# A change to a kernel

A Trainium2 kernel in raw Bass. Each change is traced through the code before it is run; then its result is given, and at the end why.

## The inputs

From the reference program:

~~~python
kernel_name = 'mk_xattn_ffn_d2_seqx_r8_913b9a'
~~~

The reference program's inputs, by name, type and shape:

~~~text
x: float32 [2, 256, 128]
ctx_1024: float32 [2, 512, 128]
mask_SxS2_ik0: int32 [256, 512]
L0_xattn_w_q: float32 [128, 128]
L0_xattn_b_q: float32 [128]
L0_xattn_w_k: float32 [128, 128]
L0_xattn_b_k: float32 [128]
L0_xattn_w_v: float32 [128, 128]
L0_xattn_b_v: float32 [128]
L0_xattn_w_out: float32 [128, 128]
L0_xattn_b_out: float32 [128]
L0_ffn_gate_w: float32 [16, 128]
L0_ffn_gate_bias: float32 [16]
L0_ffn_w1: float32 [16, 96, 128]
L0_ffn_w2: float32 [16, 128, 96]
L0_ffn_w3: float32 [16, 96, 128]
L0_ffn_ws1: float32 [96, 128]
L0_ffn_ws2: float32 [128, 96]
L0_ffn_ws3: float32 [96, 128]
L1_xattn_Wq: float32 [128, 128]
L1_xattn_bq: float32 [128]
L1_xattn_Wk: float32 [128, 128]
L1_xattn_bk: float32 [128]
L1_xattn_Wv: float32 [128, 128]
L1_xattn_bv: float32 [128]
L1_xattn_Wo: float32 [128, 128]
L1_xattn_bo: float32 [128]
L1_xattn_ln_g: float32 [128]
L1_xattn_ln_b: float32 [128]
L1_ffn_gate_w: float32 [128, 8]
L1_ffn_w1: float32 [8, 128, 256]
L1_ffn_b1: float32 [8, 256]
L1_ffn_ln1_g: float32 [8, 256]
L1_ffn_ln1_b: float32 [8, 256]
L1_ffn_w2: float32 [8, 256, 128]
L1_ffn_b2: float32 [8, 128]
L1_ffn_ln_g: float32 [128]
L1_ffn_ln_b: float32 [128]
~~~

## The kernel

This version passes the check below. Parts that the changes do not touch are left out, as marked.

~~~python
from contextlib import ExitStack
import numpy as np
import concourse.bass as bass
from concourse import mybir
F32, BF16, I32 = mybir.dt.float32, mybir.dt.bfloat16, mybir.dt.int32
ALU = mybir.AluOpType
ACT = mybir.ActivationFunctionType
AX = mybir.AxisListType
B, S, S2, D = 2, 256, 512, 128
H, DK = 16, 8
QT, KT = S // 128, S2 // 128
PARTS = 3
STACK = PARTS * PARTS * DK
MAX_ROW = 96
ROWS_K = MAX_ROW + PARTS
MG = 2
E0, I0 = 16, 96
T0 = E0 * I0 // 128
E1, H1 = 8, 256
GROUPS0 = 4
HG = 4
NG = H // HG
VW = 32
SCALE = float(DK) ** -0.5
EPS = 1e-5
MASKED = -float(2.0 ** 100)
LOWEST = -3.0e38
LAG = 5
BEGUN = 4
PV_LAG = LAG + HG
HEADS = B * H
ROW_NAMES = ["bv0", "bo0", "bv1", "bo1", "lnf_g", "lnf_b"]
COL_BK0, COL_BQ0, COL_BK1, COL_BQ1, COL_LNG, COL_LNB, COL_G1 = 0, 1, 2, 3, 4, 5, 6
COL_B1 = COL_G1 + 2 * E1
NCOLS = COL_B1 + 2 * E1
def attention_ffn_kernel(nc, x, ctxT, mask, maskT, attn_w, cols, rows, gate_bias, ties, ident,
                         gate0, gate1, wg0, wu0, wd0, wsd0, select0, wu1, bu1, wd1, bd1, out):
    ctx = ExitStack()
    with ctx:
        def sb(name, shape, dt=F32):
            return ctx.enter_context(nc.sbuf_tensor(name, shape, dt))
        def sem(name):
            return ctx.enter_context(nc.semaphore(name))
        k_bounce = [nc.dram_tensor(f"k_bounce{i}", [PARTS, 128, S2], BF16, kind="Internal").ap()
                    for i in range(4)]
        q_bounce = [nc.dram_tensor(f"q_bounce{i}", [PARTS, PARTS, 128, S], BF16, kind="Internal").ap()
                    for i in range(4)]
        x_sb = sb("x_sb", [128, B, QT, D])
        ctxT_sb = sb("ctxT_sb", [128, B, S2])
        probs = sb("probs", [128, 2 * HG, KT * S])
        mask_q = probs[:, 0, :].bitcast(I32).rearrange("p (t k) -> p t k", t=QT)
        mask_k = probs[:, 1, :].bitcast(I32).rearrange("p (t q) -> p t q", t=KT)
        experts_w = sb("experts_w", [128, 2 * (T0 * 128 + I0) + T0 * D])
        early = sb("early", [128, 4 * (2 * S2 + PARTS * S2 // 2)])
        shared_area = sb("shared_area", [128, T0 * 128])
        aw = sb("aw", [128, 2, 4, 128])
        W_K, W_Q, W_V, W_O = 0, 1, 2, 3
# ... lines 58 to 69 left out
        wsd0_sb = sb("wsd0_sb", [I0, D])
        sel_f = shared_area[0:PARTS * E0, :].rearrange("p (t r) -> p t r", t=T0)
        wu1_sb = experts_w[:, 0:E1 * H1].rearrange("p (e n) -> p e n", e=E1)
        bu1_sb = sb("bu1_sb", [128, E1 * H1 // 128])
        wd1_sb = experts_w[:, E1 * H1:2 * E1 * H1].rearrange("p (t d) -> p t d", t=2 * E1)
        bd1_sb = sb("bd1_sb", [E1, D])
        idb = sb("idb", [128, 128], BF16)
        sel = sb("sel", [PARTS * E0, T0, 128], BF16)
        bias_q = sb("bias_q", [128, QT, S2])
        bias_k = sb("bias_k", [128, KT, S], BF16)
        minus_half = sb("minus_half", [128, 4])
        ones_parts = sb("ones_parts", [PARTS, 128], BF16)
        minus_ones = sb("minus_ones", [PARTS, S2], BF16)
        zero_rows = sb("zero_rows", [MAX_ROW - STACK, S2], BF16)
        bu1_part = sb("bu1_part", [128, PARTS, E1 * H1 // 128], BF16)
        bu1_rest = sb("bu1_rest", [128, E1 * H1 // 128])
        bu1_rows = ctxT_sb[0:PARTS].rearrange("p b k -> p (b k)").bitcast(BF16)
        k_full = [early[:, i * S2:(i + 1) * S2] for i in range(4)]
        k_rest = [early[:, (4 + i) * S2:(5 + i) * S2] for i in range(4)]
        part_cols = PARTS * S2 // 2
        k_part = [early[:, 8 * S2 + i * part_cols:8 * S2 + (i + 1) * part_cols].bitcast(BF16)
                  .rearrange("p (a s) -> p a s", a=PARTS) for i in range(4)]
        q_rest = sb("q_rest", [128, S])
        q_part = [sb(f"q_part{b}", [128, PARTS, S], BF16) for b in range(B)]
        k_stack = sb("k_stack", [ROWS_K, B, H, S2], BF16)
        q_stack = sb("q_stack", [ROWS_K, B, H, S], BF16)
        v_ext = [sb(f"v_ext{l}", [128, B * KT, H * (DK + 1) + VW - DK - 1]) for l in range(2)]
        v_heads = [v[:, :, 0:H * (DK + 1)].rearrange("p t (h c) -> p t h c", h=H) for v in v_ext]
# ... lines 98 to 100 left out
        table = sb("table", [128, 4])
        discard = sb("discard", [128, QT, S2], BF16)
        o_sb = sb("o_sb", [128, 2, S])
        rden = sb("rden", [128, QT, HG])
# ... lines 105 to 126 left out
        r_gsum = sb("r_gsum", [128, QT, GROUPS0])
        r_ge, r_gt = [bias_q[:, t, 0:S2 // 2].bitcast(BF16).rearrange("p (t i j) -> p t i j", t=QT, i=E0)
                      for t in range(QT)]
        r_rank = sb("r_rank", [128, QT, E0])
# ... lines 131 to 138 left out
        def late(at, size, pattern, **kw):
            return early[:, at:at + size].rearrange(pattern, **kw)
# ... lines 141 to 153 left out
        bank = ctx.enter_context(nc.psum_tensor("bank", [128, 8, 512], F32))
        MISC, OUT = 7, 6
        ld = {n: sem(f"ld_{n}") for n in ("ctx0", "ctx1", "x", "aw0", "aw1", "col", "row", "ident", "mask",
                                          "router", "wg0", "wu0", "wd0", "sel", "wu1", "bu1", "wd1", "pad")}
        consts_ready = sem("consts_ready")
        half_ready = sem("half_ready")
        v_zeroed = [sem(f"v_zeroed{l}") for l in range(2)]
        ones_ready = sem("ones_ready")
        pad_ready = sem("pad_ready")
        mask_ready = sem("mask_ready")
        sel_ready = sem("sel_ready")
# ... lines 165 to 172 left out
        k_stacked = [sem(f"k_stacked{i}") for i in range(4)]
        first_stacked = sem("first_stacked")
        q_parts = [sem(f"q_parts{i}") for i in range(4)]
        q_written = [sem(f"q_written{i}") for i in range(4)]
        q_stacked = [sem(f"q_stacked{i}") for i in range(4)]
        v_proj = sem("v_proj")
# ... lines 179 to 221 left out
        def banks0(b, i):
            if b == 0:
                return (0, 4, 2)[i % 3], i - 3
            return (4, 2)[i % 2], PAIRS0 + i - 2 if i >= 2 else 4 + i
        @block.tensor
        def _(pe):
            mm = pe.matmul
            def misc(name):
                if use:
                    pe.wait_ge(misc_free, len(use))
                use[name] = len(use) + 1
            def k_projection(i):
                l, b = divmod(i, B)
                pe.wait_ge(ld[f"ctx{b}"], 16)
                pe.wait_ge(ld[f"aw{l}"], 16)
                mm(bank[:, i, :], aw[:, l, W_K, :], ctxT_sb[:, b, :], start=True, stop=True).then_inc(k_proj, 1)
            def v_projection(i, at):
                l, b = divmod(i, B)
                pe.wait_ge(ld[f"ctx{b}"], 16)
                pe.wait_ge(ld[f"aw{l}"], 16)
                if at == 3:
                    pe.wait_ge(k_evacuated, 4)
                for t in range(KT):
                    last = mm(bank[:, at, t * D:(t + 1) * D], ctxT_sb[:, b, t * 128:(t + 1) * 128],
                              aw[:, l, W_V, :], start=True, stop=True)
                last.then_inc(v_proj, 1)
            def transpose_tokens(n, b):
                if n == "a0":
                    pe.wait_ge(ld["ident"], 16)
                pe.wait_ge(normed[n], QT * (b + 1))
                misc(f"xT_{n}{b}")
                for t in range(QT):
                    last = pe.transpose(bank[:, MISC, t * 128:(t + 1) * 128], norm[n][b][:, t, :], idf[:, :])
                last.then_inc(misc_ready, 1)
            def q_projection(l, b):
                n = ("a0", "a1n")[l]
                pe.wait_ge(xT_ready[n], b + 1)
                misc(f"q{l}{b}")
                mm(bank[:, MISC, 0:S], aw[:, l, W_Q, :], xT[n][b][:, :], start=True, stop=True).then_inc(misc_ready, 1)
            def score_rows(n, qt):
                l, b, h = n // HEADS, n % HEADS // H, n % H
                if n == 0 and qt == 0:
                    pe.wait_ge(first_stacked, 16 * (PARTS + 1))
                    pe.wait_ge(k_evacuated, 2)
                if h == (HG if n < H else 0) and qt == 0:
                    pe.wait_ge(k_stacked[l * B + b], 16 * PARTS)
                    pe.wait_ge(q_stacked[l * B + b], 16)
                if n >= 1:
                    pe.wait_ge(max_done, 2 * (n - 1) + qt + 1)
                mm(bank[:, qt, :], q_stack[0:STACK, b, h, qt * 128:(qt + 1) * 128],
                   k_stack[0:STACK, b, h, :], start=True, stop=True).then_inc(for_max, 1)
            def max_transpose(g):
                pe.wait_ge(max_parts, g + 1)
                if g == 0:
                    pe.wait_ge(consts_ready, 1)
                misc(f"max{g}")
                o = bank[MAX_ROW:ROWS_K, MISC, 0:MG * S // 2].bitcast(BF16)
                for j in range(MG):
                    for t in range(QT):
                        at = j * S + t * 128
                        last = pe.transpose(o[:, at:at + 128], max_part[:, g % 2, j, t, :], idb[:, :])
                last.then_inc(misc_ready, 1)
            def score_cols(n, kts):
                l, b, h = n // HEADS, n % HEADS // H, n % H
                if kts[0] == 0:
                    if n % MG == 0:
                        pe.wait_ge(max_copied, n // MG + 1)
                    if n == 0:
                        pe.wait_ge(ld["pad"], 16 * 3)
                        pe.wait_ge(k_evacuated, 4)
                        pe.wait_ge(mask_ready, 2)
# ... lines 293 to 300 left out
                for kt in kts:
                    o = bank[:, at + kt // 2, kt % 2 * S:(kt % 2 + 1) * S]
                    last = mm(o, k_stack[:, b, h, kt * 128:(kt + 1) * 128], q_stack[:, b, h, :],
                              start=True, stop=(l == 1))
                    if l == 0:
# ... lines 306 to 308 left out
            def values(g, kt):
# ... lines 310 to 317 left out
                for j in range(HG):
                    h = g % NG * HG + j
                    last = mm(bank[VW * j:VW * (j + 1), OUT, 0:S], v_ext[l][:, b * KT + kt, h * (DK + 1):h * (DK + 1) + VW],
                              probs[:, (g * HG + j) % (2 * HG), kt * S:(kt + 1) * S],
                              start=(kt == 0), stop=(kt == KT - 1))
                if kt == KT - 1:
                    last.then_inc(pv_done, 1)
            def o_transpose(g):
                pe.wait_ge(o_copied, g + 1)
                misc(f"o{g}")
                for t in range(QT):
                    last = pe.transpose(bank[:, MISC, t * 128:(t + 1) * 128], o_sb[:, g % 2, t * 128:(t + 1) * 128], idf[:, :])
                last.then_inc(misc_ready, 1)
            def att_transpose(l, b):
                pe.wait_ge(att_done, NG * (l * B + b + 1))
                misc(f"attT{l}{b}")
                for t in range(QT):
                    last = pe.transpose(bank[:, MISC, t * 128:(t + 1) * 128], att[l][b][:, t, :], idf[:, :])
                last.then_inc(misc_ready, 1)
            def out_projection(l, b):
                pe.wait_ge(attT_done, l * B + b + 1)
                misc(f"out{l}{b}")
                for t in range(QT):
                    last = mm(bank[:, MISC, t * D:(t + 1) * D], attT[l][b][:, t * 128:(t + 1) * 128], aw[:, l, W_O, :],
                              start=True, stop=True)
                last.then_inc(misc_ready, 1)
            def gate_logits(l, b):
                n, e, w = (("f0", E0, g0_sb), ("f1", E1, g1_sb))[l]
                pe.wait_ge(xT_ready[n], b + 1)
                pe.wait_ge(ld["router"], 16 * 4)
                misc(f"gate{l}{b}")
                for t in range(QT):
                    last = mm(bank[:, MISC, t * e:(t + 1) * e], xT[n][b][:, t * 128:(t + 1) * 128], w[:, :],
                              start=True, stop=True)
                last.then_inc(misc_ready, 1)
            def combine_transpose(l, b):
                pe.wait_ge(combined[l], b + 1)
                misc(f"c{l}{b}")
                for t in range(QT):
                    if l == 0:
                        o = bank[0:PARTS * E0, MISC, 0:128].bitcast(BF16)
                        last = pe.transpose(o[:, t * 128:(t + 1) * 128], c_part[:, t].rearrange("p a e -> p (a e)"), idb[:, :])
                    else:
                        last = pe.transpose(bank[0:E1, MISC, t * 128:(t + 1) * 128], combine[1][b][:, t, :], idf[:, :])
                last.then_inc(misc_ready, 1)
            def bias_down1(b):
                pe.wait_ge(c_ready[1], b + 1)
                misc(f"b2{b}")
                for t in range(QT):
                    last = mm(bank[:, MISC, t * D:(t + 1) * D], cT1[b][:, t * 128:(t + 1) * 128], bd1_sb[:, :],
                              start=True, stop=True)
                last.then_inc(misc_ready, 1)
            def spread0(b, i):
                if i == 0:
                    pe.wait_ge(sel_ready, 1)
                    pe.wait_ge(c_ready[0], b + 1)
                misc(f"spread{b * PAIRS0 + i}")
                for j in range(2):
                    last = mm(bank[:, MISC, j * S:(j + 1) * S], sel[:, 2 * i + j, :], c_rows[b][:, :], start=True, stop=True)
                last.then_inc(misc_ready, 1)
            def up0(b, i):
# ... lines 379 to 397 left out
            def down0(b, i):
# ... lines 399 to 407 left out
                for j in range(1 if shared else 2):
                    w = wsd0_sb[:, :] if shared else wd0_sb[:, 2 * i + j, :]
                    for t in range(QT):
                        last = mm(bank[:, OUT, t * D:(t + 1) * D], hid0[0:m, u % 2, j, t * 128:(t + 1) * 128], w,
                                  start=(i == 0 and j == 0 and t == 0), stop=shared, skip_group_check=True)
                last.then_inc(down0_done, 1)
# ... lines 414 to 437 left out
                for e in range(2):
                    for half in range(2):
                        for t in range(QT):
                            at = half * S + t * 128
                            last = pe.transpose(bank[:, 4 + e, at:at + 128],
                                                hn1[:, w % 2, t, e, half * 128:(half + 1) * 128], idf[:, :])
                        last.then_inc(tr1_ready, 1)
            def down1(b, i):
                w = b * (E1 // 2) + i
                pe.wait_ge(gelu_done, 4 * (w + 1))
                if w == 0:
                    pe.wait_ge(o_copied, 2 * B * NG)
                    pe.wait_ge(ld["wd1"], 32)
                if w >= 1:
                    pe.wait_ge(acc_done, 4 * w)
                for e in range(2):
                    for t in range(QT):
                        for half in range(2):
                            last = mm(bank[:, OUT, (e * QT + t) * D:(e * QT + t + 1) * D],
                                      hid1[:, w % 2, 2 * e + half, t * 128:(t + 1) * 128],
                                      wd1_sb[:, 2 * (2 * i + e) + half, :], start=(half == 0), stop=(half == 1))
                last.then_inc(down1_done, 1)
            def attention(l, extra):
                for s in range(HEADS + PV_LAG):
                    n, m = l * HEADS + s, l * HEADS + s - LAG
                    if l * BEGUN <= s < HEADS:
                        score_rows(n, 0)
                    if 0 <= s - LAG < HEADS:
                        score_cols(m, range(0, KT // 2))
                    if l * BEGUN <= s < HEADS:
                        score_rows(n, 1)
                    if s % MG == 1 and 0 <= (s - 3) // MG < HEADS // MG:
                        max_transpose(l * HEADS // MG + (s - 3) // MG)
                    if 0 <= s - LAG < HEADS:
                        score_cols(m, range(KT // 2, KT))
                    if s % HG == (PV_LAG + 1) % HG and s >= PV_LAG + HG:
                        o_transpose(l * B * NG + (s - PV_LAG) // HG - 1)
                    if s >= PV_LAG:
                        values(l * B * NG + (s - PV_LAG) // HG, (s - PV_LAG) % HG)
                    for at, f in extra:
                        if at == s:
                            f()
            k_projection(0)
            transpose_tokens("a0", 0)
            q_projection(0, 0)
            k_projection(1)
            transpose_tokens("a0", 1)
            v_projection(0, 4)
            q_projection(0, 1)
            v_projection(1, 5)
            v_projection(2, OUT)
            k_projection(2)
            k_projection(3)
            v_projection(3, 3)
            attention(0, [
                (27, lambda: att_transpose(0, 0)),
                (28, lambda: out_projection(0, 0)),
                (30, lambda: transpose_tokens("f0", 0)),
                (31, lambda: gate_logits(0, 0)),
                (36, lambda: up0(0, 0)),
            ])
            up0(0, 1)
            o_transpose(B * NG - 1)
            up0(0, 2)
            combine_transpose(0, 0)
            spread0(0, 0)
            att_transpose(0, 1)
            spread0(0, 1)
            down0(0, 0)
            out_projection(0, 1)
            spread0(0, 2)
            down0(0, 1)
            spread0(0, 3)
            up0(0, 3)
            transpose_tokens("f0", 1)
            down0(0, 2)
            gate_logits(0, 1)
            spread0(0, 4)
            up0(0, 4)
            down0(0, 3)
            spread0(0, 5)
            up0(0, 5)
            down0(0, 4)
            up0(0, 6)
            down0(0, 5)
            up0(1, 0)
            down0(0, 6)
            combine_transpose(0, 1)
            spread0(1, 0)
            up0(1, 1)
            spread0(1, 1)
            down0(1, 0)
            transpose_tokens("a1n", 0)
            spread0(1, 2)
            up0(1, 2)
            down0(1, 1)
            q_projection(1, 0)
            spread0(1, 3)
            up0(1, 3)
            down0(1, 2)
            spread0(1, 4)
            up0(1, 4)
            down0(1, 3)
            spread0(1, 5)
            up0(1, 5)
            down0(1, 4)
# ... lines 544 to 596 left out
        def _(dve):
            steps = [0]
            def then(ins):
                steps[0] += 1
                ins.then_inc(dve_step, 1)
                dve.wait_ge(dve_step, steps[0])
            def noted(ins):
                steps[0] += 1
                ins.then_inc(dve_step, 1)
            tt, ts, copy = dve.tensor_tensor, dve.tensor_scalar, dve.tensor_copy
            def norm_stats(n, b, src):
                for t in range(QT):
                    (then if t == QT - 1 else noted)(dve.bn_stats(stats[:, t, :], src[:, t, :]))
                for t in range(QT):
                    dve.bn_aggr(mean_var[n, b][:, t, :], stats[:, t, :]).then_inc(var_ready[n], 1)
            def normalise(n, b, src):
                dve.wait_ge(rstd_ready[n], b + 1)
                for t in range(QT):
                    ins = ts(norm[n][b][:, t, :], src[:, t, :], mean_var[n, b][:, t, 0:1], rstd[n, b][:, t:t + 1],
                             ALU.subtract, ALU.mult)
                    if n in normed:
                        ins.then_inc(normed[n], 1)
                    else:
                        (then if t == QT - 1 else noted)(ins)
            def xT_copy(n, b):
                dve.wait_ge(misc_ready, use[f"xT_{n}{b}"])
                if n == "a1n":
                    then(ts(xT[n][b][:, :], bank[:, MISC, 0:S], col[:, COL_LNG:COL_LNG + 1],
                            col[:, COL_LNB:COL_LNB + 1], ALU.mult, ALU.add))
                else:
                    then(copy(xT[n][b][:, :], bank[:, MISC, 0:S]))
                dve.sem_inc(xT_ready[n], 1)
                dve.sem_inc(misc_free, 1)
            def q_split(l, b):
                i = l * B + b
                c = (COL_BQ0, COL_BQ1)[l]
                if l == 1:
                    dve.wait_ge(q_written[b], 16 * PARTS)
                dve.wait_ge(misc_ready, use[f"q{l}{b}"])
                then(ts(q_part[b][:, 0, :], bank[:, MISC, 0:S], col[:, c:c + 1], None, ALU.add))
                then(dve.scalar_tensor_tensor(out=q_rest[:, :], in0=bank[:, MISC, 0:S], scalar=col[:, c:c + 1],
                                              in1=q_part[b][:, 0, :], op0=ALU.add, op1=ALU.subtract))
                dve.sem_inc(misc_free, 1)
                then(copy(q_part[b][:, 1, :], q_rest[:, :]))
                tt(q_part[b][:, 2, :], q_rest[:, :], q_part[b][:, 1, :], ALU.subtract).then_inc(q_parts[i], 1)
            def v_copy(i, at):
                l, b = divmod(i, B)
                dve.wait_ge(v_proj, i + 1)
                dve.wait_ge(v_zeroed[l], 2)
                dve.wait_ge(ld["row"], 16)
                if i == 3:
                    dve.wait_ge(k_evacuated, 4)
                src = bank[:, at, :].rearrange("p (t h d) -> p t h d", t=KT, h=H)
                bias = row[:, ROW_NAMES.index(f"bv{l}"), :].rearrange("p (h d) -> p h d", h=H)
                for t in range(KT):
                    ins = tt(v_heads[l][:, b * KT + t, :, 0:DK], src[:, t], bias, ALU.add)
                    (then if t == KT - 1 else noted)(ins)
                dve.sem_inc(v_ready, 1)
# ... lines 655 to 670 left out
            def divide(g):
                l, b = g // (B * NG), g % (B * NG) // NG
                dve.wait_ge(misc_ready, use[f"o{g}"])
                src = bank[:, MISC, 0:S].rearrange("p (t j v) -> p t j v", t=QT, j=HG)
                then(dve.reciprocal(rden[:, :, :], src[:, :, :, DK]))
                o = att[l][b][:, :, g % NG * HG * DK:(g % NG + 1) * HG * DK].rearrange("p t (j d) -> p t j d", j=HG)
                then(tt(o, src[:, :, :, 0:DK], rden[:, :, :].unsqueeze(3).to_broadcast([128, QT, HG, DK]), ALU.mult))
                dve.sem_inc(att_done, 1)
                dve.sem_inc(misc_free, 1)
            def attT_copy(l, b):
                dve.wait_ge(misc_ready, use[f"attT{l}{b}"])
                then(copy(attT[l][b][:, :], bank[:, MISC, 0:S]))
                dve.sem_inc(attT_done, 1)
                dve.sem_inc(misc_free, 1)
            def add_attention(l, b):
                s = 2 * l
                dve.wait_ge(misc_ready, use[f"out{l}{b}"])
                dve.wait_ge(res_bias_ready[s], b + 1)
                r = res[s + 1][b]
                then(tt(r, bank[:, MISC, 0:S].rearrange("p (t d) -> p t d", t=QT), res_bias[s][b][:, :, :], ALU.add))
                dve.sem_inc(misc_free, 1)
                if s + 1 == 3:
                    dve.sem_inc(res_ready[3], 1)
                norm_stats(("f0", "f1")[l], b, r)
            def ranks(values, e, beats_ge, beats_gt):
                mine = values.unsqueeze(3).to_broadcast([128, QT, e, e])
                other = values.unsqueeze(2).to_broadcast([128, QT, e, e])
                ge, gt = beats_ge[:, :, 0:e, 0:e], beats_gt[:, :, 0:e, 0:e]
                noted(tt(ge, other, mine, ALU.is_ge))
# ... lines 700 to 707 left out
            def route0(b, part):
# ... lines 709 to 727 left out
                elif part == 1:
# ... lines 729 to 731 left out
                    for t in range(QT):
                        keep = r_keep[:, t, :].unsqueeze(2).to_broadcast([128, GROUPS0, E0 // GROUPS0])
                        ins = tt(v[:, t], v[:, t], keep, ALU.mult)
                        (then if t == QT - 1 else noted)(ins)
                    for t in range(QT):
                        drop = r_drop[:, t, :].unsqueeze(2).to_broadcast([128, GROUPS0, E0 // GROUPS0])
                        ins = tt(v[:, t], v[:, t], drop, ALU.add)
                        (then if t == QT - 1 else noted)(ins)
# ... lines 740 to 754 left out
            def c_copy(l, b):
                dve.wait_ge(misc_ready, use[f"c{l}{b}"])
                if l == 0:
                    then(copy(c_rows[b][:, :], bank[0:PARTS * E0, MISC, 0:128].bitcast(BF16)))
                else:
                    then(copy(cT1[b][:, :], bank[0:E1, MISC, 0:S]))
                dve.sem_inc(c_ready[l], 1)
                dve.sem_inc(misc_free, 1)
            def gate_shift1(b):
                dve.wait_ge(misc_ready, use[f"gate1{b}"])
                src = bank[:, MISC, 0:QT * E1].rearrange("p (t e) -> p t e", t=QT)
                then(dve.tensor_reduce(r_small[:, 0, :], src, AX.X, ALU.max))
                then(tt(r_score[:, :, 0:E1], src, r_small[:, 0, :].unsqueeze(2).to_broadcast([128, QT, E1]), ALU.subtract))
                dve.sem_inc(misc_free, 1)
                dve.sem_inc(gate_in, 1)
            def route1(b, part):
                e = r_exp[:, :, 0:E1]
                if part == 0:
                    dve.wait_ge(gate_exp[1], b + 1)
                    then(dve.tensor_reduce(r_small[:, 0, :], e, AX.X, ALU.add))
                    then(dve.reciprocal(r_small[:, 1, :], r_small[:, 0, :]))
                    then(tt(r_score[:, :, 0:E1], e, r_small[:, 1, :].unsqueeze(2).to_broadcast([128, QT, E1]), ALU.mult))
                    return
                ranks(r_score[:, :, 0:E1], E1, r_ge, r_gt)
# ... lines 779 to 782 left out
                then(dve.reciprocal(r_small[:, 1, :], r_small[:, 0, :]))
                tt(c[:, :, :], c[:, :, :], r_small[:, 1, :].unsqueeze(2).to_broadcast([128, QT, E1]), ALU.mult)\
                    .then_inc(combined[1], 1)
            def hidden0(b, i):
# ... lines 787 to 798 left out
            def add_experts0(b):
                dve.wait_ge(down0_done, (b + 1) * PAIRS0)
                for t in range(QT):
                    ins = tt(res[2][b][:, t, :], bank[:, OUT, t * D:(t + 1) * D], res[1][b][:, t, :], ALU.add)
                    ins.then_inc(res_ready[2], 1)
                dve.wait_ge(res_ready[2], QT * (b + 1))
                norm_stats("a1", b, res[2][b])
# ... lines 806 to 818 left out
            def normalise1(b, i):
                w = b * (E1 // 2) + i
                dve.wait_ge(rstd1_ready, w + 1)
                if w >= 2:
                    dve.wait_ge(tr1_ready, 4 * (w - 1))
                for e in range(2):
                    ts(hn1[:, w % 2, 0, e, :], bank[:, 2 * (w % 2), e * H1:(e + 1) * H1],
                       mv1[:, w % 2, e, 0:1], rs1[:, w % 2, e:e + 1], ALU.subtract, ALU.mult).then_inc(norm1_done[0], 1)
            def start_acc(b):
                dve.wait_ge(misc_ready, use[f"b2{b}"])
                then(tt(acc[b][:, :, :], bank[:, MISC, 0:S].rearrange("p (t d) -> p t d", t=QT), norm["f1"][b][:, :, :], ALU.add))
                dve.sem_inc(misc_free, 1)
            def accumulate1(b, i):
                w = b * (E1 // 2) + i
                dve.wait_ge(down1_done, w + 1)
                for e in range(2):
# ... lines 835 to 838 left out
                    for t in range(QT):
                        at = (e * QT + t) * D
                        dve.scalar_tensor_tensor(out=acc[b][:, t, :], in0=bank[:, OUT, at:at + D],
                                                 scalar=combine[1][b][:, t, 2 * i + e:2 * i + e + 1], in1=acc[b][:, t, :],
                                                 op0=ALU.mult, op1=ALU.add).then_inc(acc_done, 1)
            def last_stats(b):
                dve.wait_ge(acc_done, 4 * (E1 // 2) * (b + 1))
                norm_stats("out", b, acc[b])
            def finish(b):
                normalise("out", b, acc[b])
                g = row[:, ROW_NAMES.index("lnf_g"), :].unsqueeze(1).to_broadcast([128, QT, D])
                then(tt(norm["out"][b][:, :, :], norm["out"][b][:, :, :], g, ALU.mult))
                dve.wait_ge(res_bias_ready[3], b + 1)
                tt(result[:, b], norm["out"][b][:, :, :], res_bias[3][b][:, :, :], ALU.add).then_inc(stored_ready, 1)
            def attention(l, extra):
                for s in range(HEADS + PV_LAG):
                    n = l * HEADS + s
                    if s % HG == (PV_LAG + 2) % HG and s > PV_LAG + HG:
                        divide(l * B * NG + (s - PV_LAG) // HG - 1)
                    if l * BEGUN <= s < HEADS:
                        head_max(n, 0)
                    for at, f in extra:
                        if at == s - 0.5:
                            f()
                    if l * BEGUN <= s < HEADS:
                        head_max(n, 1)
                    for at, f in extra:
                        if at == s:
                            f()
            def first_k_rest():
                dve.wait_ge(ld["col"], 16)
                dve.wait_ge(k_evacuated, 1)
                dve.scalar_tensor_tensor(out=k_rest[0][:, :], in0=bank[:, 0, :], scalar=col[:, COL_BK0:COL_BK0 + 1],
                                         in1=k_part[0][:, 0, :], op0=ALU.add, op1=ALU.subtract).then_inc(k_rest_ready[0], 1)
            def first_k_third():
                dve.wait_ge(k_second, 1)
                tt(k_part[0][:, 2, :], k_rest[0][:, :], k_part[0][:, 1, :], ALU.subtract).then_inc(k_parts[0], 1)
            def bias_for_rows():
                dve.wait_ge(ld["mask"], 32)
                ts(bias_q[:, :, :], mask_q[:, :, :], 0.0, MASKED, ALU.is_equal, ALU.mult).then_inc(mask_ready, 1)
            def bias_for_cols():
                dve.wait_ge(ld["mask"], 32)
                ts(bias_k[:, :, :], mask_k[:, :, :], 0.0, MASKED, ALU.is_equal, ALU.mult).then_inc(mask_ready, 1)
            dve.wait_ge(ld["x"], 16)
            norm_stats("a0", 0, x_sb[:, 0])
            normalise("a0", 0, x_sb[:, 0])
            first_k_rest()
            xT_copy("a0", 0)
            first_k_third()
            q_split(0, 0)
            norm_stats("a0", 1, x_sb[:, 1])
            bias_for_rows()
            normalise("a0", 1, x_sb[:, 1])
            v_copy(0, 4)
            xT_copy("a0", 1)
            q_split(0, 1)
            attention(0, [
                (0, lambda: v_copy(3, 3)),
                (1, lambda: v_copy(1, 5)),
                (2, bias_for_cols),
                (3, lambda: v_copy(2, OUT)),
                (27.5, lambda: attT_copy(0, 0)),
                (28.5, lambda: add_attention(0, 0)),
                (29.5, lambda: normalise("f0", 0, res[1][0])),
                (30.5, lambda: xT_copy("f0", 0)),
                (32, lambda: route0(0, 0)),
                (33, lambda: route0(0, 1)),
                (35, lambda: route0(0, 2)),
                (36, lambda: route0(0, 3)),
            ])
            divide(B * NG - 1)
            c_copy(0, 0)
            hidden0(0, 0)
            attT_copy(0, 1)
            hidden0(0, 1)
            add_attention(0, 1)
            hidden0(0, 2)
            normalise("f0", 1, res[1][1])
            xT_copy("f0", 1)
            hidden0(0, 3)
            route0(1, 0)
            route0(1, 1)
            hidden0(0, 4)
            route0(1, 2)
            hidden0(0, 5)
            route0(1, 3)
            hidden0(0, 6)
            c_copy(0, 1)
            add_experts0(0)
            hidden0(1, 0)
            normalise("a1", 0, res[2][0])
            norm_stats("a1n", 0, norm["a1"][0])
            normalise("a1n", 0, norm["a1"][0])
            hidden0(1, 1)
            xT_copy("a1n", 0)
            hidden0(1, 2)
            q_split(1, 0)
            hidden0(1, 3)
            hidden0(1, 4)
            hidden0(1, 5)
            head_max(HEADS + 0, 0)
            head_max(HEADS + 0, 1)
            head_max(HEADS + 1, 0)
            head_max(HEADS + 1, 1)
            hidden0(1, 6)
            head_max(HEADS + 2, 0)
            head_max(HEADS + 2, 1)
            head_max(HEADS + 3, 0)
# ... lines 947 to 967 left out
            attT_copy(1, 1)
            stats1(0, 1)
            normalise1(0, 1)
            add_attention(1, 1)
            stats1(0, 2)
            accumulate1(0, 0)
            normalise("f1", 1, res[3][1])
            normalise1(0, 2)
            xT_copy("f1", 1)
            gate_shift1(1)
            stats1(0, 3)
            accumulate1(0, 1)
            normalise1(0, 3)
            route1(1, 0)
            stats1(1, 0)
            route1(1, 1)
            accumulate1(0, 2)
            normalise1(1, 0)
            c_copy(1, 1)
            stats1(1, 1)
            start_acc(1)
            accumulate1(0, 3)
            last_stats(0)
            normalise1(1, 1)
            finish(0)
            stats1(1, 2)
            accumulate1(1, 0)
            normalise1(1, 2)
            stats1(1, 3)
            accumulate1(1, 1)
            normalise1(1, 3)
            accumulate1(1, 2)
            accumulate1(1, 3)
            last_stats(1)
            finish(1)
        @block.scalar
        def _(act):
            def k_evacuate(i):
                c = (COL_BK0, COL_BK1)[i // B]
                act.wait_ge(k_proj, i + 1)
                if i >= 1:
                    act.activation(k_full[i][:, :], bank[:, i, :], ACT.Identity, bias=col[:, c:c + 1])
                act.activation(k_part[i][:, 0, :], bank[:, i, :], ACT.Identity, bias=col[:, c:c + 1]).then_inc(k_evacuated, 1)
            def k_second_part(i):
                act.wait_ge(k_rest_ready[i], 1)
                act.copy(k_part[i][:, 1, :], k_rest[i][:, :]).then_inc(k_second, 1)
            act.dma_start(aw[:, 0], attn_w[:, 0]).then_inc(ld["aw0"], 16)
            act.dma_start(col[:, :], cols).then_inc(ld["col"], 16)
            act.dma_start(row[:, :, :], rows.to_broadcast([128, len(ROW_NAMES), D])).then_inc(ld["row"], 16)
            act.dma_start(aw[:, 1], attn_w[:, 1]).then_inc(ld["aw1"], 16)
            act.wait_ge(pad_ready, 2)
            act.dma_start(q_stack[STACK:MAX_ROW].rearrange("r b h s -> r (b h) s"),
                          zero_rows[:, 0:S].unsqueeze(1).to_broadcast([MAX_ROW - STACK, B * H, S])).then_inc(ld["pad"], 16)
            act.dma_start(k_stack[STACK:MAX_ROW].rearrange("r b h s -> r (b h) s"),
                          zero_rows[:, :].unsqueeze(1).to_broadcast([MAX_ROW - STACK, B * H, S2])).then_inc(ld["pad"], 16)
            act.dma_start(k_stack[MAX_ROW:ROWS_K].rearrange("r b h s -> r (b h) s"),
                          minus_ones[:, :].unsqueeze(1).to_broadcast([PARTS, B * H, S2])).then_inc(ld["pad"], 16)
            act.dma_start(sel_f[:, :, :], select0).then_inc(ld["sel"], 16)
            act.wait_ge(half_ready, 1)
            act.activation(table[:, :], minus_half[:, :], ACT.Exp)
            act.wait_ge(ld["col"], 16)
            k_evacuate(0)
            k_second_part(0)
            k_evacuate(1)
            k_evacuate(2)
            k_evacuate(3)
            k_second_part(1)
            k_second_part(2)
            k_second_part(3)
            def sel_cast():
                act.wait_ge(ld["sel"], 16)
                act.copy(sel[:, :, :], sel_f[:, :, :]).then_inc(sel_ready, 1)
            def max_copy(g):
                b, h = g % (HEADS // MG) // (H // MG), g % (H // MG) * MG
                act.wait_ge(misc_ready, use[f"max{g}"])
                act.copy(q_stack[MAX_ROW:ROWS_K, b, h:h + MG, :].rearrange("p h s -> p (h s)"),
                         bank[MAX_ROW:ROWS_K, MISC, 0:MG * S // 2].bitcast(BF16)).then_inc(max_copied, 1)
                act.wait_ge(max_copied, g + 1)
                act.sem_inc(misc_free, 1)
            def exponentials(n):
                g = n // HG
                act.wait_ge(scores_ready, n + 1)
                if n >= 2 * HG:
                    act.wait_ge(pv_done, g - 1)
                at = 2 + 2 * (n % 2)
                act.activation(probs[:, n % (2 * HG), :], bank[:, at:at + 2, :].rearrange("p a n -> p (a n)"), ACT.Exp,
                               scale=SCALE).then_inc(exp_done, 1)
            def o_copy(g):
                act.wait_ge(pv_done, g + 1)
                if g >= 2:
                    act.wait_ge(misc_ready, use[f"o{g - 2}"])
                act.copy(o_sb[:, g % 2, :], bank[:, OUT, 0:S]).then_inc(o_copied, 1)
            def gate_exponential(l, b):
                e, src = (E0, bank[:, MISC, 0:QT * E0].rearrange("p (t e) -> p t e", t=QT)) if l == 0 else \
                    (E1, r_score[:, :, 0:E1])
                if l == 0:
                    act.wait_ge(misc_ready, use[f"gate0{b}"])
                else:
                    act.wait_ge(gate_in, b + 1)
                if b == 1:
                    act.wait_ge(combined[l], 1)
                elif l == 1:
                    act.wait_ge(combined[0], B)
                ins = act.activation(r_exp[:, :, 0:e], src, ACT.Exp, scale=(-1.0, 1.0)[l])
                ins.then_inc(gate_exp[l], 1)
                if l == 0:
                    act.wait_ge(gate_exp[l], b + 1)
                    act.sem_inc(misc_free, 1)
            def attention(l, extra):
                for s in range(HEADS + PV_LAG):
                    if s % MG == 1 and 0 <= (s - 3) // MG < HEADS // MG:
                        max_copy(l * HEADS // MG + (s - 3) // MG)
                    if 0 <= s - LAG < HEADS:
                        exponentials(l * HEADS + s - LAG)
                    if s % HG == (PV_LAG - 1) % HG and s >= PV_LAG:
                        o_copy(l * B * NG + (s - PV_LAG) // HG)
                    for at, f in extra:
                        if at == s:
                            f()
            def c_evacuate(b, i):
                u = b * PAIRS0 + i
                if u >= 2:
                    act.wait_ge(hid0_ready, u - 1)
                act.wait_ge(misc_ready, use[f"spread{u}"])
                act.copy(c_sb[:, u % 2], bank[:, MISC, :].rearrange("p (j s) -> p j s", j=2)).then_inc(c_spread, 1)
                act.wait_ge(c_spread, b * (PAIRS0 - 1) + i + 1)
                act.sem_inc(misc_free, 1)
            def silu(b, i):
                u = b * PAIRS0 + i
                at, _ = banks0(b, i)
                if u >= 2:
                    act.wait_ge(hid0_ready, u - 1)
                act.wait_ge(gu_ready, u + 1)
                if i == T0 // 2:
                    ins = act.activation(silu_g[0:I0, u % 2, 0, :], bank[0:I0, at, 0:S], ACT.Silu)
                else:
                    ins = act.activation(silu_g[:, u % 2], bank[:, at:at + 2, 0:S], ACT.Silu)
                ins.then_inc(silu_done, 1)
            def normalise1(b, i):
                w = b * (E1 // 2) + i
                act.wait_ge(rstd1_ready, w + 1)
                if w >= 2:
                    act.wait_ge(tr1_ready, 4 * (w - 1))
                for e in range(2):
                    k = 2 + e
                    act.activation(hn1[:, w % 2, 1, e, :], bank[:, 2 * (w % 2) + 1, e * H1:(e + 1) * H1], ACT.Identity,
                                   bias=shift1[:, w % 2, k:k + 1], scale=rs1[:, w % 2, k:k + 1]).then_inc(norm1_done[1], 1)
            def gelu1(b, i):
                w = b * (E1 // 2) + i
                if w >= 2:
                    act.wait_ge(down1_done, w - 1)
                for e in range(2):
                    for half in range(2):
                        k = 2 * e + half
                        c = 2 * (2 * i + e) + half
                        act.wait_ge(tr1_ready, 4 * w + 2 * e + 2)
                        act.activation(hid1[:, w % 2, k, :], bank[:, 4 + e, half * S:(half + 1) * S], ACT.Gelu,
                                       bias=col[:, COL_B1 + c:COL_B1 + c + 1],
                                       scale=col[:, COL_G1 + c:COL_G1 + c + 1]).then_inc(gelu_done, 1)
# ... lines 1127 to 1181 left out
        def _(pool):
            steps = [0]
            def then(ins):
                steps[0] += 1
                ins.then_inc(pool_step, 1)
                pool.wait_ge(pool_step, steps[0])
            def root(n, b):
                pool.wait_ge(var_ready[n], QT * (b + 1))
                then(pool.tensor_scalar(var_eps[:, :], mean_var[n, b][:, :, 1], EPS, None, ALU.add))
                pool.tensor_tensor(rstd[n, b][:, :], var_eps[:, :], minus_half[:, 0:QT], ALU.pow).then_inc(rstd_ready[n], 1)
            def add_row(s, b, name):
                r = row[:, ROW_NAMES.index(name), :].unsqueeze(1).to_broadcast([128, QT, D])
                if s == 0:
                    pool.wait_ge(ld["row"], 16)
                    pool.wait_ge(ld["x"], 16)
                if s == 2:
                    pool.wait_ge(res_ready[2], QT * (b + 1))
                if s == 3:
                    pool.wait_ge(res_ready[3], b + 1)
                pool.tensor_tensor(res_bias[s][b][:, :, :], res[s][b], r, ALU.add).then_inc(res_bias_ready[s], 1)
            pool.memset(minus_half[:, :], -0.5).then_inc(half_ready, 1)
            pool.memset(zero_rows[:, :], 0.0).then_inc(pad_ready, 1)
            pool.memset(minus_ones[:, :], -1.0).then_inc(pad_ready, 1)
            pool.memset(ones_parts[:, :], 1.0).then_inc(ones_ready, 1)
            for l in range(2):
# ... lines 1207 to 1213 left out
            def max_split(g):
                pool.wait_ge(max_done, 2 * MG * (g + 1))
                if g >= 2:
                    pool.wait_ge(misc_ready, use[f"max{g - 2}"])
                m = row_max[:, g % 2]
                part = [max_part[:, g % 2, :, :, a] for a in range(PARTS)]
                then(pool.tensor_copy(part[0], m))
                then(pool.tensor_tensor(max_rest[:, :, :], m, part[0], ALU.subtract))
                then(pool.tensor_copy(part[1], max_rest[:, :, :]))
                pool.tensor_tensor(part[2], max_rest[:, :, :], part[1], ALU.subtract).then_inc(max_parts, 1)
            def k_split(i):
                pool.wait_ge(k_evacuated, i + 1)
                pool.tensor_tensor(k_rest[i][:, :], k_full[i][:, :], k_part[i][:, 0, :], ALU.subtract).then_inc(k_rest_ready[i], 1)
                pool.wait_ge(k_second, i + 1)
                pool.tensor_tensor(k_part[i][:, 2, :], k_rest[i][:, :], k_part[i][:, 1, :], ALU.subtract).then_inc(k_parts[i], 1)
            def tie_cast():
                pool.wait_ge(ld["router"], 16 * 4)
                pool.tensor_copy(tie[:, :, :], tie_f[:, :, :]).then_inc(tie_ready, 1)
            def bias_split1():
                pool.wait_ge(ld["bu1"], 16)
                then(pool.tensor_copy(bu1_part[:, 0, :], bu1_sb[:, :]))
                then(pool.tensor_tensor(bu1_rest[:, :], bu1_sb[:, :], bu1_part[:, 0, :], ALU.subtract))
                then(pool.tensor_copy(bu1_part[:, 1, :], bu1_rest[:, :]))
                pool.tensor_tensor(bu1_part[:, 2, :], bu1_rest[:, :], bu1_part[:, 1, :], ALU.subtract).then_inc(bu1_split, 1)
            def maxima(groups, extra):
                for g in groups:
                    max_split(g)
                    for at, f in extra:
                        if at == g:
                            f()
# ... lines 1244 to 1263 left out
            def root1(w):
                pool.wait_ge(var1_ready, 4 * (w + 1))
                then(pool.tensor_scalar(ve1[:, :], mv1[:, w % 2, :, 1], EPS, None, ALU.add))
                then(pool.tensor_scalar(minus_mean[:, :], mv1[:, w % 2, :, 0], -1.0, None, ALU.mult))
                if w >= 2:
                    for t in range(QT):
                        pool.wait_ge(norm1_done[t], 2 * (w - 1))
                then(pool.tensor_tensor(rs1[:, w % 2, :], ve1[:, :], minus_half[:, :], ALU.pow))
                pool.tensor_tensor(shift1[:, w % 2, :], minus_mean[:, :], rs1[:, w % 2, :], ALU.mult).then_inc(rstd1_ready, 1)
# ... lines 1273 to 1286 left out
        def _(sp):
# ... lines 1288 to 1293 left out
            def k_out(i):
                sp.wait_ge(k_parts[i], 1)
                sp.dma_start(k_bounce[i].rearrange("a p s -> p a s"), k_part[i][:, :, :]).then_inc(k_written[i], 16)
            def k_in(i, heads, signal):
                sp.wait_ge(k_written[i], 16)
                for a in range(PARTS):
                    sp.dma_start(k_stack[a * PARTS * DK:(a + 1) * PARTS * DK, i % B, heads, :],
                                 k_bounce[i].rearrange("j (d h) s -> (j d) h s", h=H)[:, heads, :]).then_inc(signal, 16)
            def q_out(i):
                sp.wait_ge(q_parts[i], 1)
                for a in range(PARTS):
                    sp.dma_start(q_bounce[i][:, a].rearrange("a p s -> p a s"), q_part[i % B][:, :, :])\
                        .then_inc(q_written[i], 16)
            def q_in(i, heads, signal):
                sp.wait_ge(q_written[i], 16 * PARTS)
                sp.dma_start(q_stack[0:STACK, i % B, heads, :],
                             q_bounce[i].rearrange("i j (d h) s -> (i j d) h s", h=H)[:, heads, :]).then_inc(signal, 16)
            first, rest, every = slice(0, HG), slice(HG, H), slice(0, H)
            k_out(0)
            q_out(0)
            k_in(0, first, first_stacked)
            q_in(0, first, first_stacked)
            k_in(0, rest, k_stacked[0])
            q_in(0, rest, q_stacked[0])
# ... lines 1318 to 1324 left out
            sp.dma_start(g1_sb[:, :], gate1).then_inc(ld["router"], 16)
            sp.dma_start(gbias[:, :], gate_bias.to_broadcast([128, E0])).then_inc(ld["router"], 16)
            sp.dma_start(tie_f[:, :, :], ties.to_broadcast([128, E0, E0])).then_inc(ld["router"], 16)
            sp.dma_start(bu1_sb[:, :], bu1).then_inc(ld["bu1"], 16)
            sp.dma_start(wg0_sb[:, :], wg0).then_inc(ld["wg0"], 16)
# ... lines 1330 to 1353 left out
def kernel(**inputs):
# ... lines 1355 to 1357 left out
    def head_minor(w):
        return w.reshape(H, DK, *w.shape[1:]).swapaxes(0, 1).reshape(w.shape)
    def proj(l):
        q, k, v, o = (("L0_xattn_w_q", "L0_xattn_w_k", "L0_xattn_w_v", "L0_xattn_w_out"),
                      ("L1_xattn_Wq", "L1_xattn_Wk", "L1_xattn_Wv", "L1_xattn_Wo"))[l]
        return np.stack([head_minor(a[k]).T, head_minor(a[q]).T, a[v].T, a[o].T], axis=1)
# ... lines 1364 to 1372 left out
    select = np.tile((expert_of_row[None] == index[:, None, None]).astype(np.float32), (PARTS, 1, 1))
    arrays = {
# ... lines 1375 to 1389 left out
        "wsd0": a["L0_ffn_ws2"].T,
        "select0": select,
        "wu1": a["L1_ffn_w1"].transpose(1, 0, 2),
        "bu1": a["L1_ffn_b1"].reshape(128, E1 * H1 // 128),
# ... lines 1394 to 1398 left out
    args = [nc.dram_tensor(k, v.shape, mybir.dt.from_np(v.dtype), kind="ExternalInput").ap() for k, v in arrays.items()]
    args.append(nc.dram_tensor("out_0", (B, S, D), F32, kind="ExternalOutput").ap())
# ... lines 1401 to 1404 left out
~~~

## The check

Each version is built for the chip and then run in the instruction-level simulator with its race detector on. The run must end, and the outputs must be finite and agree with the reference within bounds. A version can fail by a data race, a semaphore race, a deadlock, NaN or inf, wrong values, a read of memory that it has not written, or a refusal by the build. The simulator fills memory that was never written with NaN and refuses most reads of bytes that still belong to an earlier tile.

## Change 1, to the kernel above

~~~diff
--- before.py
+++ after.py
@@ -485,11 +485,11 @@
             v_projection(0, 4)
             q_projection(0, 1)
             v_projection(1, 5)
-            v_projection(2, OUT)
-            k_projection(2)
-            k_projection(3)
-            v_projection(3, 3)
             attention(0, [
+                (0, lambda: k_projection(2)),
+                (0, lambda: k_projection(3)),
+                (1, lambda: v_projection(2, OUT)),
+                (2, lambda: v_projection(3, 3)),
                 (27, lambda: att_transpose(0, 0)),
                 (28, lambda: out_projection(0, 0)),
                 (30, lambda: transpose_tokens("f0", 0)),
@@ -893,7 +893,7 @@
             xT_copy("a0", 1)
             q_split(0, 1)
             attention(0, [
-                (0, lambda: v_copy(3, 3)),
+                (3, lambda: v_copy(3, 3)),
                 (1, lambda: v_copy(1, 5)),
                 (2, bias_for_cols),
                 (3, lambda: v_copy(2, OUT)),
@@ -1015,20 +1015,23 @@
             act.dma_start(col[:, :], cols).then_inc(ld["col"], 16)
             act.dma_start(row[:, :, :], rows.to_broadcast([128, len(ROW_NAMES), D])).then_inc(ld["row"], 16)
             act.dma_start(aw[:, 1], attn_w[:, 1]).then_inc(ld["aw1"], 16)
-            act.wait_ge(pad_ready, 2)
-            act.dma_start(q_stack[STACK:MAX_ROW].rearrange("r b h s -> r (b h) s"),
-                          zero_rows[:, 0:S].unsqueeze(1).to_broadcast([MAX_ROW - STACK, B * H, S])).then_inc(ld["pad"], 16)
-            act.dma_start(k_stack[STACK:MAX_ROW].rearrange("r b h s -> r (b h) s"),
-                          zero_rows[:, :].unsqueeze(1).to_broadcast([MAX_ROW - STACK, B * H, S2])).then_inc(ld["pad"], 16)
-            act.dma_start(k_stack[MAX_ROW:ROWS_K].rearrange("r b h s -> r (b h) s"),
-                          minus_ones[:, :].unsqueeze(1).to_broadcast([PARTS, B * H, S2])).then_inc(ld["pad"], 16)
-            act.dma_start(sel_f[:, :, :], select0).then_inc(ld["sel"], 16)
             act.wait_ge(half_ready, 1)
             act.activation(table[:, :], minus_half[:, :], ACT.Exp)
             act.wait_ge(ld["col"], 16)
+            def pad_rows():
+                act.wait_ge(pad_ready, 2)
+                act.wait_ge(first_stacked, 16)
+                act.dma_start(q_stack[STACK:MAX_ROW].rearrange("r b h s -> r (b h) s"),
+                              zero_rows[:, 0:S].unsqueeze(1).to_broadcast([MAX_ROW - STACK, B * H, S])).then_inc(ld["pad"], 16)
+                act.dma_start(k_stack[STACK:MAX_ROW].rearrange("r b h s -> r (b h) s"),
+                              zero_rows[:, :].unsqueeze(1).to_broadcast([MAX_ROW - STACK, B * H, S2])).then_inc(ld["pad"], 16)
+                act.dma_start(k_stack[MAX_ROW:ROWS_K].rearrange("r b h s -> r (b h) s"),
+                              minus_ones[:, :].unsqueeze(1).to_broadcast([PARTS, B * H, S2])).then_inc(ld["pad"], 16)
+                act.dma_start(sel_f[:, :, :], select0).then_inc(ld["sel"], 16)
             k_evacuate(0)
             k_second_part(0)
             k_evacuate(1)
+            pad_rows()
             k_evacuate(2)
             k_evacuate(3)
             k_second_part(1)
~~~

### Trace

1. Diff hunks, in order.
   - PE preamble: `v_projection(2, OUT)`, `k_projection(2)`, `k_projection(3)` and `v_projection(3, 3)` leave the preamble. They become extras of `attention(0)` at s = 0, 0, 1, 2. This touches banks 2, 3, 6 and semaphores `k_proj`, `v_proj`.
   - DVE: `v_copy(3, 3)` moves from s = 0 to s = 3, listed before `v_copy(2, OUT)`. This touches bank 3, `v_ext[1]` and the order behind `v_ready`.
   - ACT: three pad DMAs and the `sel_f` DMA move into `pad_rows()`, called after `k_evacuate(1)`. They keep `pad_ready` >= 2 and gain `act.wait_ge(first_stacked, 16)`.

2. PE order by hand.
   - s = 0: `score_rows(0, 0)` waits `first_stacked` 64 and `k_evacuated` 2, then writes bank 0. `score_rows(0, 1)` writes bank 1. K projections 2 and 3 then write banks 2 and 3, raising `k_proj` to 3 and 4.
   - s = 1: score rows wait `max_done` 1 and 2, then V projection 2 writes bank 6.
   - s = 2: score rows wait 3 and 4, then V projection 3 waits `k_evacuated` 4 and overwrites bank 3.
   The increments keep V order 0, 1, 2, 3, so the thresholds `i + 1` still name the right projections.

3. Does the ACT queue deadlock? `k_evacuate(0)` needs `k_proj` 1. `k_second_part(0)` needs `k_rest_ready[0]`, which comes from DVE `first_k_rest`. `k_evacuate(1)` needs `k_proj` 2, still in the PE preamble. `pad_rows` then waits for SP. SP issues `k_out(0)` after `k_parts[0]`, which comes from `first_k_third` after `k_second` 1. That is already posted by ACT. `q_out(0)` needs `q_split(0, 0)`, which needs `q_projection(0, 0)`, also in the preamble. So `first_stacked` rises without anything behind `pad_rows`. PE gets `k_evacuated` 2 before `pad_rows` and reaches `k_projection(2)`. `k_evacuate(2)` and `k_evacuate(3)` follow, and no cycle appears in printed lines.

4. Does DVE wait on something PE has behind DVE? At s = 0 and 1 the maxima need score rows 0 and 1. `v_copy(1, 5)` needs `v_proj` 2, from the preamble. At s = 2 it computes maxima and `bias_for_cols`. At s = 3, `head_max(3, ...)` needs PE s = 3, which follows `v_projection(3, 3)`. That one needs `k_evacuated` 4, supplied by step 3. `v_copy(3, 3)` then finds `v_proj` 4. The body of `head_max` is left out; its `max_done` increments are taken from the PE and Pool waits. No printed cycle.

5. Bank 3 is the risky PSUM place: the order of V copies was 0, 3, 1, 2 and is now 0, 1, 3, 2. Can `score_cols(0)` write bank 3 before DVE reads V 3? A count on `v_ready` in the left-out lines of `score_cols` could now mean another copy. The printed order settles it. At s = 5, `score_rows(5, 0)` waits `max_done` 2*4+1 = 9, which needs maxima of head 4. DVE issues those after the s = 3 extras, and `v_copy` ends its writes with `then`, whose wait blocks the DVE queue. `score_cols(0, ...)` comes later on PE, so bank 3 has been read. The same chain covers banks 4, 5 and 6.

6. Are K projections 2 and 3 overwriting live data? Nothing printed before them uses banks 2 or 3; evacuation 4 precedes V 3. `start=True` clears only that bank's bits. Closed by `if at == 3: pe.wait_ge(k_evacuated, 4)`.

7. Memory of the moved DMAs. Rows 72 to 95 of `q_stack` and 72 to 98 of `k_stack` are disjoint from rows 0 to 71 written by SP. Sources are covered by `pad_ready` 2, the total of the two Pool memsets. `score_cols(0)` waits `ld["pad"]` 48, the total of the three DMAs. `score_rows` reads only `0:STACK`. `max_copy` writes the `q_stack` rows 96 to 98, outside the pad. `sel_cast` waits `ld["sel"]` 16. Data is sound here.

8. The new wait: which increments can meet `act.wait_ge(first_stacked, 16)`? The writers are `k_in(0, first, first_stacked)`, a loop of `PARTS` = 3 DMAs of +16 each, then `q_in(0, first, first_stacked)`, one more +16. Inside `k_in` the only wait is `k_written[0]`, before the loop, so all three DMAs are in flight together. `q_in` waits only for `q_written[0]`, not for those DMAs, so it too may overlap them. The total is 64.

9. Does one SP queue order those increments? The Trainium skill's DMA page says completion is not FIFO per issuing engine. It also says that with DMAs in flight sharing a semaphore, a value can be filled by engine completions of a later one. So 16 may mean the first K DMA, the second, the third, the Q DMA or a mixture. No line orders the second DMA after ACT's wait. The wait therefore has no fixed producer.

10. Is this like the kernel's other waits? `first_stacked` on PE is waited at `16 * (PARTS + 1)` = 64, the full total. `ld["pad"]` is waited at 48, `ld["mask"]` at 32, `ld["router"]` at 64 and `q_written` at 48, each matching its printed group size. `k_evacuated` and `v_proj` are intermediate counts but come from one compute queue's instructions. The partial threshold over several concurrent DMAs is new.

11. Could harmlessness of the data close it? ACT uses no bytes of those DMAs after the wait; it serves as a delay. Values would therefore be right whichever DMA meets it. The check, however, counts a semaphore race separately from a data race, and the ambiguous increment remains.

12. Forecast. The PSUM reordering is held by the `max_done` chain, the pad rows by full totals, and no deadlock is seen. The fault left is the partial wait of 16 on `first_stacked`, met by any of several unordered DMA increments on every schedule's structure. The race detector is expected to report a semaphore race there, ahead of any numerical comparison.

Verdict before the run: it fails with a semaphore race (chance of passing: 10 in 100).

### Result

The version failed with a semaphore race.

~~~text
SemaphoreRace: Activation (I-3233) waits for semaphore $147 first_stacked >= 16, which can be met by SP (I-4301) (incremented it to 16) and also by SP (I-4305) (incremented it to 64): on hardware the wait may pass after either.
~~~

## Trying a fix

Steps 8 to 10 found it: I-3233 is the `act.wait_ge(first_stacked, 16)` in `pad_rows`, and 16 is only part of the 64 that the three K DMAs and the Q DMA on SP post. I-4301 and I-4305 raise `first_stacked` to 16 and 64. The wait needs the full group, `16 * (PARTS + 1)`.

~~~diff
--- before.py
+++ after.py
@@ -1021,5 +1021,5 @@
             def pad_rows():
                 act.wait_ge(pad_ready, 2)
-                act.wait_ge(first_stacked, 16)
+                act.wait_ge(first_stacked, 16 * (PARTS + 1))
                 act.dma_start(q_stack[STACK:MAX_ROW].rearrange("r b h s -> r (b h) s"),
                               zero_rows[:, 0:S].unsqueeze(1).to_broadcast([MAX_ROW - STACK, B * H, S])).then_inc(ld["pad"], 16)
~~~

All four increments are now needed, so no choice among them remains, and the pad DMAs still start late. The longer wait adds `q_in(0, first, first_stacked)`, whose chain runs through `q_split(0, 0)` and `q_projection(0, 0)`; neither needs ACT work behind `pad_rows`. PE already waits for the same 64 before K projections 2 and 3. The remaining risk is a left-out wait on `v_ready` or a left-out reuse of memory that the earlier message hid. Chance of passing: 87 in 100.

The patched version passed the check.

The run confirms that a wait for the full 64 removes the semaphore race, and that no second fault stood behind it in the simulator; the patched version was not run on a chip. The patch cures the fault and keeps every move of change 1. It gives up the overlap of the pad DMAs with the four first stacking DMAs, whose bytes ACT never needs. The printed lines show no other wait to mend.

## Why change 1 failed

A wait on a semaphore that several DMAs in flight raise, none of them ordered after another or after the wait, has one meaning only at their full total. The message shows it for the threshold 16; the Trainium skill's DMA page supports the rule, since completion is not FIFO per issuing engine. Before the change the printed ACT lines had no wait on `first_stacked`, and PE waited for the full total. On a chip the wait could pass early, but the pad rows are disjoint from the stacked rows and `sel_f` lies in `shared_area`, so by the printed code only the start time of the four DMAs in `pad_rows` would vary (not run).

The trace in hindsight. The forecast was right, and steps 8 and 9 decided it; both hold. Step 11 rightly separated harmless data from the semaphore fault. Step 10 claims too much where it says that each wait matches "its printed group size": the DMAs that raise `ld["mask"]` are in left-out lines, and only three of the four increments behind `ld["router"]` at 64 are printed. The forecast does not rest on those two. Steps 4 and 5 rested partly on the left-out bodies of `head_max` and `score_cols`; the pass of the patched version, which keeps the moved projections and copies, settles for the simulator the doubts about bank 3, the copy order and deadlock.

To carry over. When a change adds or alters a wait on a semaphore that several DMAs raise, count every increment that can be in flight together: a threshold that only part of them is needed to meet names no particular DMA, even when all are issued from one queue. An increment that the wait does not count is safe when it is ordered after the wait or after the increments that the wait counts; here neither held.
